# A change to a kernel

A Trainium2 kernel in raw Bass. Each change is traced through the code before it is run; then its result is given, and at the end why.

## The inputs

From the reference program:

~~~python
kernel_name = 'mk_decoder_preln_d2_seqx_r8_9673e3'
~~~

The reference program's inputs, by name, type and shape:

~~~text
x: float32 [32, 64, 256]
ctx_512: float32 [32, 64, 64]
L0_attn_Wq: float32 [256, 256]
L0_attn_Wk: float32 [256, 256]
L0_attn_Wv: float32 [256, 256]
L0_attn_Wp: float32 [256, 256]
L0_ffn_gate_w: float32 [64, 256]
L0_ffn_gu_w: float32 [64, 128, 256]
L0_ffn_dp_w: float32 [64, 256, 64]
L0_ffn_sh_gate_w: float32 [64, 256]
L0_ffn_sh_up_w: float32 [64, 256]
L0_ffn_sh_down_w: float32 [256, 64]
L0_ffn_sh_gate1_w: float32 [1, 256]
L1_attn_w_project: float32 [768, 256]
L1_attn_w_out: float32 [256, 256]
L1_xattn_Wq: float32 [2048, 256]
L1_xattn_w_kc_q: float32 [16, 128, 192]
L1_xattn_w_kc_kv: float32 [16, 128, 64]
L1_xattn_W_qr: float32 [16, 192, 64]
L1_xattn_W_kr: float32 [16, 64, 64]
L1_xattn_Wo: float32 [256, 2048]
L1_ffn_gate_w: float32 [256, 768]
L1_ffn_up_w: float32 [256, 768]
L1_ffn_down_w: float32 [768, 256]
L1_ffn_gate_scale: float32 [768]
L1_ffn_up_scale: float32 [768]
L1_ffn_down_scale: float32 [256]
~~~

## The kernel

This version passes the check below. Parts that the changes do not touch are left out, as marked.

~~~python
from collections import namedtuple
from contextlib import ExitStack
import concourse.bass as bass
from concourse import mybir
F32 = mybir.dt.float32
BF16 = mybir.dt.bfloat16
F16 = mybir.dt.float16
I32 = mybir.dt.int32
ALU = mybir.AluOpType
ACT = mybir.ActivationFunctionType
AX = mybir.AxisListType
P = 128
SEQ = 64
# ... lines 14 to 20 stand in the diff
KV = 8
CTX = 64
EXPERTS = 64
NE = EXPERTS + 2
PAIRS = NE // 2
WCOLS = 2 * DC * P + D
# ... lines 27 to 33 stand in the diff
DCQ = 192
EPS = 1e-5
ROUND = 1.5 * 2.0 ** 23
F8STEP = 1.5 * 2.0 ** 20
F8MIN = 2.0 ** -6
# ... lines 39 to 50 stand in the diff
l_q_ps l_q l_rope l_s_ps l_sub l_exp l_p l_pt_ps l_pt l_cT_ps l_cT l_o_ps
y_done out_stored
""".split()
Signals = namedtuple("Signals", SIGNALS)
STATS = (("bn", 6), ("mv", 2), ("ve", 1), ("rstd", 1), ("am", 1), ("sc", 1), ("dq", 1), ("c3", 3), ("mx", 48), ("mr", 48),
         ("rr", 48), ("rmax", 16), ("l", 32), ("rl", 32), ("m8", 8), ("nm", 1), ("sg", 1), ("a", 16), ("b", 16), ("c", 16))
Stats = namedtuple("Stats", [name for name, _ in STATS])
class Place:
    sem = last = i = None
# ... lines 60 to 83 stand in the diff
        cst = sb("cst", [P, C_END])
# ... lines 85 to 97 left out
        wsum = sb("wsum", [P, 16])
        wabs = wsum[:, 0:4]
# ... lines 100 to 129 stand in the diff
            at[0] += n
            return r
# ... lines 132 to 134 left out
        wout_s = region(P, DC * D).rearrange("p (c n) -> p c n", c=DC)
        fcols = 2 * DC * FFN + FC * D
# ... lines 137 to 153 stand in the diff
        wkckv_s = xT_hi[:, 0, :].bitcast(F32).rearrange("p (h n) -> p h n", h=HEADS)
        woT_s = sb("woT_pair", [P, 2, 2, D])
        DONE_B = BLOCKS * PAIRS
        block = ctx.enter_context(nc.Block())
        def b3(ap, n):
            return ap.unsqueeze(2).broadcast_to([ap.shape[0], ap.shape[1], n])
        def rep(ap, n):
            return ap.unsqueeze(1).broadcast_to([ap.shape[0], n, ap.shape[1]])
        def g16(ap, n):
            return ap.rearrange("p (h d) -> p h d", d=n)
        @block.sync
        def _(sp):
            for free in (S.h32, S.h_lo, S.s2_done):
                sp.sem_inc(free, 2)
            sp.sem_inc(S.acc_read, 1)
            sp.dma_start(cst[:], consts).then_inc(S.const_loaded, 16)
            sp.dma_start(mraw[:], maskb).then_inc(S.const_loaded, 16)
            sp.dma_start(l0raw, l0w).then_inc(S.l0_loaded, 16)
# ... lines 172 to 181 stand in the diff
            for dst, src in ((wproj_s, wproj), (wout_s, wout), (fsc, ffn_scale), (dsc, down_scale)):
                sp.dma_start(dst, src).then_inc(S.w1_loaded, 16)
            sp.dma_start(woT_s[:, 0], woT[:, 0]).then_inc(S.woT_even, 16)
            sp.dma_start(woT_s[:, 1], woT[:, 1]).then_inc(S.woT_odd, 16)
            for m in range(2, 8):
                sp.wait_ge(S.p_an_ps, m - 1)
                sp.dma_start(woT_s[:, m % 2], woT[:, m]).then_inc((S.woT_even, S.woT_odd)[m % 2], 16)
            sp.wait_ge(S.p_an_ps, 8)
            sp.dma_start(fraw, ffn_w).then_inc(S.f_loaded, 16)
            with sp.Fori(0, BLOCKS) as nb:
                sp.wait_ge(S.y_done, nb + 1)
                sp.dma_start(out[:, bass.ds(nb * TPB, TPB), :], x[:, bass.ds(nb * TPB, TPB), :]).then_inc(S.out_stored, 16)
            sp.wait_ge(S.out_stored, 16 * BLOCKS)
        @block.tensor
        def _(pe):
# ... lines 197 to 202 left out
            pe.wait_ge(S.consts_ready, 1)
            pe.wait_ge(S.prep, 1)
            pe.matmul(psW[0][:, 0:4], ones[:], wsum[:, 0:4], start=True, stop=True).then_inc(S.sums_ps, 1)
            pe.wait_ge(S.tern_ready, 1)
            def probs_T(u, exp_done, n, out_signal):
                pe.wait_ge(exp_done, n)
                transposes(psS[u], chunks(E[u], 8)).then_inc(out_signal, 1)
            with pe.Fori(0, TILES // SLOTS) as i:
                t = [SLOTS * i + u for u in slot]
                n = [SLOTS * i + (u + 1) for u in slot]
                for u in slot:
                    pe.wait_ge(S.a_xn, n[u])
# ... lines 215 to 218 left out
                for u in slot:
                    pe.wait_ge(S.a_xT, n[u])
# ... lines 221 to 246 left out
                for u in slot:
                    pe.wait_ge(S.a_yn, n[u])
                    transposes(psW[u], chunks(qkv[u], 2)).then_inc(S.a_yT_ps, 1)
# ... lines 250 to 254 left out
                for u in slot:
                    pe.wait_ge(S.x_xn, n[u])
                    pe.wait_ge(S.x_kv, n[u])
                    transposes(psW[u], chunks(xn[u], 2) + chunks(E[u], 2)).then_inc(S.x_opT_ps, 1)
# ... lines 259 to 264 stand in the diff
                                last = pe.matmul(psS[u][64 * b:64 * b + 64, 512 * r:512 * r + 512],
# ... lines 266 to 268 left out
                        last.then_inc((S.x_s_ps0, S.x_s_ps1)[c], 1)
                    for u in slot:
                        probs_T(u, (S.x_exp0, S.x_exp1)[c], n[u], (S.x_pt_ps0, S.x_pt_ps1)[c])
                    for u in slot:
                        pe.wait_ge((S.x_pt0, S.x_pt1)[c], n[u])
# ... lines 274 to 280 stand in the diff
                        last.then_inc((S.x_y_ps0, S.x_y_ps1)[c], 1)
                for u in slot:
                    pe.wait_ge(S.m_xn, n[u])
                    transposes(psW[u], chunks(xn[u], 2)).then_inc(S.m_xT_ps, 1)
                for u in slot:
                    pe.wait_ge(S.m_xT, n[u])
                    for c in range(DC):
# ... lines 288 to 305 stand in the diff
                pe.wait_ge(S.rwx_ready, g + 1)
# ... lines 307 to 310 left out
                last.then_inc(S.gu_ps, 1)
# ... lines 312 to 324 stand in the diff
                expert_in(nb, 0, 0)
# ... lines 326 to 330 left out
                expert_in(nb, PAIRS - 1, 0)
# ... lines 332 to 337 stand in the diff
                if m:
# ... lines 339 to 470 left out
        def _(act):
            def copy(o, i, **kw):
                return act.activation(o, i, ACT.Copy, **kw)
            act.wait_ge(S.const_loaded, 32)
            def pt_copy(u, ps_done, n, out_signal):
                act.wait_ge(ps_done, n)
                copy(PT[u].rearrange("p m q -> p (m q)"), psS[u]).then_inc(out_signal, 1)
            def values_bd(u, src, dst):
                for b in range(2):
                    for j in range(2):
# ... lines 481 to 505 stand in the diff
                    act.wait_ge(S.a_yT_ps, n[u])
                    copy(opT[u][:, 0:2].rearrange("p c q -> p (c q)"), psW[u][:, 0:256]).then_inc(S.a_yT, 1)
                for u in slot:
# ... lines 509 to 513 left out
                    for b in range(2):
                        for j in range(2):
                            last = copy(vbx[u][64 * j:64 * j + 64, b, :, j, :], c3[64 * b:64 * b + 64])
# ... lines 517 to 527 stand in the diff
                    act.wait_ge(S.m_xT_ps, n[u])
                    copy(opT[u][:, 0:2].rearrange("p c q -> p (c q)"), psW[u][:, 0:256]).then_inc(S.m_xT, 1)
# ... lines 530 to 534 left out
                for u in slot:
# ... lines 536 to 542 stand in the diff
                act.activation(b_sg[s], PS[:, 3 * s, :], ACT.Silu, scale=1.0 / WSCALE).then_inc(S.sg, 1)
# ... lines 544 to 550 stand in the diff
                expert_unit(nb, PAIRS - 1, 0)
            for m in range(8):
                act.wait_ge(S.p_g_ps, m + 1)
                copy(E[0][0:96, 0:256], PS[0:96, 0, 0:256]).then_inc(S.p_g, 1)
                act.wait_ge(S.p_t_ps, m + 1)
                copy(E[0][:, 256:384], PS[:, 1, 0:128]).then_inc(S.p_t, 1)
# ... lines 557 to 562 stand in the diff
                nl = [SLOTS * i + (u + 1) for u in slot]
                for u in slot:
                    act.wait_ge(S.a_xT_ps, n[u])
                    copy(opT[u][:, 0:2].rearrange("p c q -> p (c q)"), psW[u][:, 0:256]).then_inc(S.a_xT, 1)
                for u in slot:
                    act.wait_ge(S.a_qkv_ps, n[u])
                    copy(qkv[u][:, 0:D], psW[u][:, 0:D], scale=HD ** -0.5)
                    copy(qkv[u][:, D:3 * D], psW[u][:, D:3 * D]).then_inc(S.a_qkv, 1)
                for u in slot:
                    act.wait_ge(S.a_qkv, n[u])
# ... lines 573 to 582 stand in the diff
                    act.wait_ge(S.a_yT_ps, n[u])
                    copy(opT[u][:, 0:2].rearrange("p c q -> p (c q)"), psW[u][:, 0:256]).then_inc(S.a_yT, 1)
                for u in slot:
# ... lines 586 to 592 stand in the diff
                    last.then_inc(S.x_vbd, 1)
                    act.wait_ge(S.x_opT, n[u])
# ... lines 595 to 598 left out
                    act.wait_ge(S.l_q_ps, nl[u])
# ... lines 600 to 606 stand in the diff
                    act.wait_ge(S.l_cT_ps, nl[u])
                    copy(kq[u], psS[u]).then_inc(S.l_cT, 1)
                for u in slot:
                    act.wait_ge(S.m_xT_ps, n[u])
                    copy(opT[u][:, 0:2].rearrange("p c q -> p (c q)"), psW[u][:, 0:256]).then_inc(S.m_xT, 1)
# ... lines 612 to 616 left out
            with act.Fori(0, BLOCKS) as nb:
                for m in range(FC):
                    s = m % 2
                    act.wait_ge(S.gu_ps, nb * FC + (DONE_B + m + 1))
                    act.activation(b_sg[s], PS[:, 3 * s, :], ACT.Silu, scale=fsc[:, m:m + 1]).then_inc(S.sg, 1)
                    act.wait_ge(S.h32, nb * FC + (DONE_B + m + 3))
                    act.wait_ge(S.s2_done, nb * FC + (DONE_B + m + 1))
                    copy(b_hi[s], b_h[s]).then_inc(S.h_hi, 1)
        @block.gpsimd
        def _(pool):
            pool.memset(nhalf[:], -0.5)
# ... lines 628 to 640 stand in the diff
            pool.wait_ge(S.consts_ready, 1)
            def rsqrt(u, var, n, rstd):
                pool.wait_ge(var, n)
                pool.tensor_tensor(T[u].rstd, T[u].ve, nhalf[:], ALU.pow).then_inc(rstd, 1)
# ... lines 645 to 675 left out
            with pool.Fori(0, BLOCKS) as nb:
                pool.wait_ge(S.acc_read, nb + 1)
                spread_routing(nb, 0, 0)
                spread_routing(nb, 1, 1)
                with pool.Fori(0, (PAIRS - 3) // 2) as j:
                    for s in range(2):
                        pool.wait_ge(S.gu_ps, nb * PAIRS + 2 * j + (s + 1))
                        spread_routing(nb, 2 * j + (s + 2), s)
                        expert_lo(nb, 2 * j + s, s)
                pool.wait_ge(S.gu_ps, nb * PAIRS + (PAIRS - 2))
                spread_routing(nb, PAIRS - 1, 0)
                expert_lo(nb, PAIRS - 3, 0)
                expert_lo(nb, PAIRS - 2, 1)
# ... lines 689 to 696 stand in the diff
                nl = [SLOTS * i + (u + 1) for u in slot]
                for u in slot:
                    rsqrt(u, S.a_var, n[u], S.a_rstd)
                for u in slot:
                    pool.wait_ge(S.a_qkT, n[u])
# ... lines 702 to 721 left out
        def _(dve):
            at = Place()
            def step(ins):
                ins.then_inc(at.sem, 1)
                at.done += 1
            def mine():
                if at.done:
                    dve.wait_ge(at.sem, (SLOTS * at.steps) * at.i + (at.steps * at.u + at.done))
                else:
                    dve.wait_ge(at.last[0], (SLOTS * at.last[1]) * at.i + at.last[1] * (at.u + 1))
# ... lines 732 to 762 left out
            dve.wait_ge(S.pool_init, 1)
            def xt(t):
                return x[:, bass.ds(t, 1), :].rearrange("p a d -> p (a d)")
            def norm(t, var, rstd, xn_done=None, after=None):
                def moments(u, n, mine):
                    if after is not None:
                        dve.wait_ge(after, n)
                        dve.sem_inc(S.dve_passed, 1)
                    step(dve.bn_stats(T[u].bn, xt(t[u])))
                    mine()
                    dve.sem_inc(S.dve_passed, 1)
                    step(dve.bn_aggr(T[u].mv, T[u].bn))
                    mine()
# ... lines 776 to 782 stand in the diff
                        ins.then_inc(xn_done, 1)
                return (moments, 2), (apply, 1 if xn_done is None else 0)
            def less_max(scores, sub_done):
                def stage(u, n, mine):
# ... lines 787 to 793 stand in the diff
                    dve.wait_ge(S.m_hi, n)
                    for c in range(DC):
                        last = dve.tensor_tensor(xT_lo[:, c, bass.ds(t[u] * P, P)], opT[u][:, c], xT_hi[:, c, bass.ds(t[u] * P, P)], ALU.subtract)
                    if done is None:
                        step(last)
                    else:
                        last.then_inc(done, 1)
                return stage, 0 if done else 1
            with dve.Fori(0, TILES // SLOTS) as i:
                t = [SLOTS * i + u for u in slot]
# ... lines 804 to 810 stand in the diff
                    step(dve.reciprocal(T[u].sc, T[u].am))
# ... lines 812 to 820 stand in the diff
                    ps = g16(psW[u][:, 0:3 * D], HD)
                    Eq = E[u][:, 0:3 * D]
# ... lines 823 to 835 left out
                    step(dve.tensor_tensor(g16(Eq, HD), ps, b3(T[u].rr, HD), ALU.mult))
# ... lines 837 to 860 stand in the diff
                    mine()
# ... lines 862 to 878 left out
                def quantize_o(u, n, mine):
# ... lines 880 to 895 left out
                    dve.tensor_tensor(xt(t[u]), xt(t[u]), E[u][:, 0:D], ALU.add).then_inc(S.a_done, 1)
# ... lines 897 to 912 stand in the diff
                    dve.wait_ge(S.m_lg_ps, n)
# ... lines 914 to 923 left out
                def weigh(u, n, mine):
# ... lines 925 to 939 left out
                    mine()
# ... lines 941 to 953 stand in the diff
                dve.scalar_tensor_tensor(b_a[s], PS[:, 3 * s + 1, :], 1.0 / WSCALE, b_sg[s], ALU.mult, ALU.mult).then_inc(S.prod, 1)
# ... lines 955 to 967 stand in the diff
            dve.tensor_scalar(fexp, fexp, F8MIN, F8STEP, ALU.max, ALU.mult).then_inc(S.prep, 1)
            dve.wait_ge(S.prep, 14)
            dve.tensor_tensor(fraw, fraw, fexp, ALU.add).then_inc(S.prep, 1)
            dve.wait_ge(S.prep, 15)
            dve.tensor_tensor(fraw, fraw, fexp, ALU.subtract).then_inc(S.prep, 1)
# ... lines 973 to 975 left out
            dve.tensor_tensor(fw16, fraw, fexp, ALU.add).then_inc(S.f_ready, 1)
            with dve.Fori(0, TILES // SLOTS) as i:
                t = [SLOTS * i + u for u in slot]
                n = [SLOTS * i + (u + 1 + TILES) for u in slot]
# ... lines 980 to 986 stand in the diff
                    mine()
                    dve.wait_ge(S.a_y_ps, n)
                    dve.tensor_tensor(g16(qkv[u][:, 0:D], HD), g16(psW[u][:, 0:D], HD), b3(T[u].rl[:, 0:16], HD), ALU.mult).then_inc(S.a_yn, 1)
                def attn_o(u, n, mine):
                    dve.wait_ge(S.a_o_ps, n)
# ... lines 992 to 1002 stand in the diff
                stages(stage_steps["c"], i, n,
# ... lines 1004 to 1006 left out
            with dve.Fori(0, BLOCKS) as nb:
                for m in range(FC):
                    s = m % 2
                    dve.wait_ge(S.sg, nb * FC + (DONE_B + m + 1))
# ... lines 1011 to 1019 stand in the diff
        return np.ascontiguousarray(w.reshape(-1, 128, w.shape[1]).transpose(1, 0, 2))
# ... lines 1021 to 1037 left out
    maskb[:, SEQ:] = np.tile(np.eye(SEQ), (1, 2))
# ... lines 1039 to 1044 left out
    ew = np.zeros((P, PAIRS, WCOLS), f)
    ew[:, :, :2 * D] = gu.reshape(PAIRS, 2, 2, 64, DC, P).transpose(5, 0, 2, 4, 1, 3).reshape(P, PAIRS, 2 * D)
    ew[:, :, 2 * D:] = dp.reshape(PAIRS, 2, D, 64).transpose(1, 3, 0, 2).reshape(P, PAIRS, D)
    return dict(
        x_in=np.ascontiguousarray(a["x"].reshape(TILES, P, D).transpose(1, 0, 2)),
        ctx_in=np.ascontiguousarray(a["ctx_512"].reshape(TILES, P, CTX).transpose(1, 0, 2)),
# ... lines 1051 to 1057 stand in the diff
        wkcqT=np.ascontiguousarray(a["L1_xattn_w_kc_q"].reshape(HEADS, P, 2, 96).transpose(3, 0, 2, 1)),
# ... lines 1059 to 1078 left out
~~~

## The check

Each version is built for the chip and then run in the instruction-level simulator with its race detector on. The run must end, and the outputs must be finite and agree with the reference within bounds. A version can fail by a data race, a semaphore race, a deadlock, NaN or inf, wrong values, a read of memory that it has not written, or a refusal by the build. The simulator fills memory that was never written with NaN and refuses most reads of bytes that still belong to an earlier tile.

## Change 1, to the kernel above

~~~diff
--- before.py
+++ after.py
@@ -14,7 +14,7 @@
 D = 256
 DC = D // P
 TILES = 16
-SLOTS = 2
+SLOTS = 4
 HEADS = 16
 HD = D // HEADS
 XHD = 8
@@ -27,7 +27,6 @@
 BLOCK = 512
 BLOCKS = TILES * P // BLOCK
 TPB = BLOCK // P
-CHUNK = PAIRS * WCOLS // TILES
 WSCALE = 64.0
 FFN = 768
 FC = FFN // P
@@ -39,12 +38,12 @@
 F8OVER = 3.4028234e38 / 460.0
 C_ID, C_M16, C_M8, C_COS, C_SIN, C_DQ, C_END = 0, 128, 136, 144, 208, 272, 320
 SIGNALS = """
-x_loaded ctx_loaded const_loaded l0_loaded wchunk_loaded w_hi w_lo router_loaded woT_even woT_odd
+x_loaded ctx_loaded const_loaded l0_loaded pair_even pair_odd w_hi w_lo router_loaded woT_even woT_odd
 pool_init consts_ready prep sums_ps tern_ready
 a_var a_rstd a_xn a_xT_ps a_xT a_qkv_ps a_qkv a_vbd a_qkT_ps a_qkT a_kbd a_s_ps a_sub a_exp a_w
 a_pt_ps a_pt a_y_ps a_yn a_yT_ps a_yT a_o_ps a_done
 x_var x_rstd x_xn x_kv x_vbd x_opT_ps x_opT x_kbd x_s_ps0 x_sub0 x_exp0 x_pt_ps0 x_pt0 x_y_ps0
-x_s_ps1 x_sub1 x_exp1 x_pt_ps1 x_pt1 x_y_ps1 x_done
+x_s_ps1 x_half x_sub1 x_exp1 x_pt_ps1 x_pt1 x_y_ps1 x_done
 m_var m_rstd m_xn m_xT_ps m_xT m_hi m_lg_ps m_negmax m_exp m_done
 dve_passed pe_passed pool_passed gu_ps rwx_ready sg prod h32 h_hi h_lo s2_done acc_read
 p_loaded p_g_ps p_g p_t_ps p_t p_an_ps p_an f_loaded f_ready w1_loaded kvd_zero
@@ -60,24 +59,24 @@
     steps = done = u = 0
 def build(nc, x_in, ctx_in, consts, maskb, l0w, router, experts, wproj, wout, wqrT, wkrT, wkcqT, wq,
           wkckv, woT, ffn_w, ffn_scale, down_scale, out):
+    nc.disable_value_cache = True
     with ExitStack() as ctx:
         def sb(name, shape, dt=F32):
             return ctx.enter_context(nc.sbuf_tensor(name, shape, dt))
         S = Signals(*(ctx.enter_context(nc.semaphore(name)) for name in SIGNALS))
-        stage_steps = {ph: [ctx.enter_context(nc.semaphore(f"{ph}_steps{k}")) for k in range(c)] for ph, c in (("a", 18), ("c", 8))}
+        stage_steps = {ph: [ctx.enter_context(nc.semaphore(f"{ph}_steps{k}")) for k in range(c)] for ph, c in (("a", 19), ("c", 8))}
         PS = ctx.enter_context(nc.psum_tensor("PS", [P, 8, 512], F32))
-        psS = [PS[:, 4 * u:4 * u + 2, :].rearrange("p a n -> p (a n)") for u in range(SLOTS)]
-        psW = [PS[:, 4 * u + 2:4 * u + 4, :].rearrange("p a n -> p (a n)") for u in range(SLOTS)]
+        psS = psW = [PS[:, 2 * u:2 * u + 2, :].rearrange("p a n -> p (a n)") for u in range(SLOTS)]
         x = sb("x", [P, TILES, D])
         ctxs = sb("ctxs", [P, TILES, CTX])
         wreg = sb("wreg", [P, PAIRS * WCOLS])
-        w_hi = wreg[:, 0:PAIRS * WCOLS // 2].bitcast(F16)
-        w_lo = wreg[:, PAIRS * WCOLS // 2:].bitcast(F16)
+        w_hi = wreg[:].bitcast(F16)
+        w_lo = w_hi[:, WCOLS:]
         xT_hi = sb("xT_hi", [P, DC, TILES * P], F16)
         xT_lo = sb("xT_lo", [P, DC, TILES * P], F16)
         rw_hi = sb("rw_hi", [P, TILES, NE], F16)
         rw_lo = sb("rw_lo", [P, TILES, NE], F16)
-        wstage = sb("wstage", [P, CHUNK])
+        wstage = sb("wstage", [P, 2, WCOLS])
         tern = sb("tern", [P, DC, 3 * D], BF16)
         ternp = sb("ternp", [P, DC, D])
         rout = sb("rout", [P, DC, EXPERTS + 1])
@@ -100,30 +99,42 @@
         wmul = wsum[:, 4:8]
         wdq = wsum[:, 8:11]
         slot = range(SLOTS)
-        xn = [sb(f"xn{u}", [P, D]) for u in slot]
-        qi = [sb(f"qi{u}", [P, D], BF16) for u in slot]
-        qiT = [sb(f"qiT{u}", [P, DC, P], BF16) for u in slot]
-        qkv = [sb(f"qkv{u}", [P, 3 * D]) for u in slot]
-        opT = [sb(f"opT{u}", [P, 4, P]) for u in slot]
-        kbd = [sb(f"kbd{u}", [P, 2, 2, 8, SEQ]) for u in slot]
-        PT = [kbd[u][:, 0].rearrange("p b h s -> p (b h s)").rearrange("p (m q) -> p m q", q=P) for u in slot]
-        kq = [kbd[u][:, 1].rearrange("p b h s -> p (b h s)") for u in slot]
-        E = [sb(f"E{u}", [P, HEADS * SEQ]) for u in slot]
-        vbd = [sb(f"vbd{u}", [P, 2, 8, 2, HD]) for u in slot]
-        vbx = [sb(f"vbx{u}", [P, 2, KV, 2, XHD]) for u in slot]
-        st = [sb(f"st{u}", [P, 352]) for u in slot]
+        end = [PAIRS * WCOLS]
+        def per_slot(name, n):
+            parts = []
+            for u in slot:
+                if u < 2:
+                    parts.append(sb(f"{name}{u}", [P, n])[:])
+                else:
+                    end[0] -= n
+                    parts.append(wreg[:, end[0]:end[0] + n])
+            return parts
+        xn = per_slot("xn", D)
+        qi = [r.bitcast(BF16) for r in per_slot("qi", D // 2)]
+        qiT = [r.bitcast(BF16).rearrange("p (c q) -> p c q", c=DC) for r in per_slot("qiT", DC * P // 2)]
+        qkv = per_slot("qkv", 3 * D)
+        opT = [r.rearrange("p (c q) -> p c q", c=4) for r in per_slot("opT", 4 * P)]
+        kbd_flat = per_slot("kbd", 4 * 8 * SEQ)
+        kbd = [r.rearrange("p (c b h s) -> p c b h s", c=2, b=2, h=8) for r in kbd_flat]
+        PT = [r[:, 0:2 * 8 * SEQ].rearrange("p (m q) -> p m q", q=P) for r in kbd_flat]
+        kq = [r[:, 2 * 8 * SEQ:] for r in kbd_flat]
+        E = per_slot("E", HEADS * SEQ)
+        vbd_flat = per_slot("vbd", 2 * 8 * 2 * HD)
+        vbx_flat = per_slot("vbx", 2 * KV * 2 * XHD)
+        vbd = [r.rearrange("p (b m j d) -> p b m j d", b=2, m=8, j=2) for r in vbd_flat]
+        vbx = [r.rearrange("p (b m j d) -> p b m j d", b=2, m=KV, j=2) for r in vbx_flat]
+        st = per_slot("st", sum(n for _, n in STATS))
         def stat(u):
             ends = [sum(n for _, n in STATS[:k + 1]) for k in range(len(STATS))]
             return Stats(*(st[u][:, end - n:end] for end, (_, n) in zip(ends, STATS)))
         T = [stat(u) for u in slot]
-        kflat = [kbd[u][:].rearrange("p c b h s -> p (c b h s)") for u in slot]
-        b_sg = [kflat[u][:, 0:512] for u in slot]
-        b_a = [kflat[u][:, 512:1024] for u in slot]
-        b_h = [kflat[u][:, 1024:1536] for u in slot]
-        b_hi = [kflat[u][:, 1536:1792].bitcast(F16) for u in slot]
-        b_lo = [kflat[u][:, 1792:2048].bitcast(F16) for u in slot]
-        b_rw = [qkv[u][:, 0:512].bitcast(F16).rearrange("p (k a c) -> p k a c", k=2, a=TPB) for u in slot]
-        l0raw = w_lo[:, 0:4 * DC * D * 2].bitcast(F32).rearrange("p (m c n) -> p m c n", m=4, c=DC)
+        b_sg = [r[:, 0:512] for r in kbd_flat]
+        b_a = [r[:, 512:1024] for r in kbd_flat]
+        b_h = [r[:, 1024:1536] for r in kbd_flat]
+        b_hi = [r[:, 1536:1792].bitcast(F16) for r in kbd_flat]
+        b_lo = [r[:, 1792:2048].bitcast(F16) for r in kbd_flat]
+        b_rw = [r[:, 0:512].bitcast(F16).rearrange("p (k a c) -> p k a c", k=2, a=TPB) for r in qkv]
+        l0raw = wreg[:, 0:4 * DC * D].rearrange("p (m c n) -> p m c n", m=4, c=DC)
         at = [0]
         def region(parts, n):
             r = wreg[0:parts, at[0]:at[0] + n]
@@ -137,17 +148,18 @@
         fw16 = region(P, fcols // 2).bitcast(F16)
         fsc = region(P, 2 * FC)
         dsc = region(P, D)
+        kvd = [region(P, 512).rearrange("p (k b n) -> p k b n", k=2, b=2) for _ in slot]
+        assert at[0] <= end[0], (at[0], end[0])
         mark = at[0]
         wqrT_s = region(64, HEADS * DCQ).rearrange("p (h n) -> p h n", h=HEADS)
         wkrT_s = region(64, HEADS * CTX).rearrange("p (h n) -> p h n", h=HEADS)
         wkcqT_s = region(96, HEADS * 2 * P).rearrange("p (h c n) -> p h c n", h=HEADS, c=2)
         wq_s = region(P, HEADS * D).rearrange("p (h n) -> p h n", h=HEADS)
         assert at[0] <= PAIRS * WCOLS, at[0]
-        kvd = [region(P, 512).rearrange("p (k b n) -> p k b n", k=2, b=2) for _ in slot]
-        assert at[0] <= PAIRS * WCOLS, at[0]
         at[0] = mark
         fraw = region(P, fcols)
         fexp = region(P, fcols)
+        assert at[0] <= PAIRS * WCOLS, at[0]
         fw_g = fw16[:, 0:DC * FFN].rearrange("p (c n) -> p c n", c=DC)
         fw_u = fw16[:, DC * FFN:2 * DC * FFN].rearrange("p (c n) -> p c n", c=DC)
         fw_d = fw16[:, 2 * DC * FFN:].rearrange("p (m n) -> p m n", m=FC)
@@ -172,10 +184,14 @@
             sp.dma_start(x[:], x_in).then_inc(S.x_loaded, 16)
             sp.dma_start(ctxs[:], ctx_in).then_inc(S.ctx_loaded, 16)
             sp.dma_start(rout[:], router).then_inc(S.router_loaded, 16)
-            sp.dma_start(wstage[:], experts[:, 0, :]).then_inc(S.wchunk_loaded, 16)
-            with sp.Fori(0, TILES - 1) as t:
-                sp.wait_ge(S.w_lo, t + 1)
-                sp.dma_start(wstage[:], experts[:, t + 1, :]).then_inc(S.wchunk_loaded, 16)
+            for p in range(2):
+                sp.dma_start(wstage[:, p], experts[:, p, :]).then_inc((S.pair_even, S.pair_odd)[p], 16)
+            with sp.Fori(0, (PAIRS - 3) // 2) as j:
+                for s in range(2):
+                    sp.wait_ge(S.w_lo, 2 * j + (s + 1))
+                    sp.dma_start(wstage[:, s], experts[:, bass.ds(2 * j + (s + 2), 1), :].rearrange("p a n -> p (a n)")).then_inc((S.pair_even, S.pair_odd)[s], 16)
+            sp.wait_ge(S.w_lo, PAIRS - 2)
+            sp.dma_start(wstage[:, 0], experts[:, PAIRS - 1, :]).then_inc(S.pair_even, 16)
             sp.wait_ge(S.s2_done, 2 + BLOCKS * PAIRS)
             for dst, src in ((wqrT_s, wqrT), (wkrT_s, wkrT), (wkcqT_s, wkcqT), (wq_s, wq), (wkckv_s, wkckv)):
                 sp.dma_start(dst, src).then_inc(S.p_loaded, 16)
@@ -259,6 +275,8 @@
                 for c in range(DC):
                     for u in slot:
                         pe.wait_ge(S.x_kbd, n[u])
+                        if c:
+                            pe.wait_ge(S.x_half, n[u])
                         pe.sem_inc(S.pe_passed, 1)
                         for b in range(2):
                             for r in range(2):
@@ -274,7 +292,7 @@
                         pe.wait_ge(S.x_vbd, n[u])
                         for m in range(8):
                             for b in range(2):
-                                last = pe.matmul(psW[u][64 * b:64 * b + 64, P * c + 16 * m:P * c + 16 * m + 16],
+                                last = pe.matmul(psW[u][64 * b:64 * b + 64, 16 * m:16 * m + 16],
                                                  PT[u][:, m, 64 * b:64 * b + 64],
                                                  vbx[u][:, b, 4 * c + m // 2].rearrange("p j d -> p (j d)"),
                                                  start=True, stop=True)
@@ -288,18 +306,19 @@
                         last = pe.matmul(psW[u][:, 512:512 + EXPERTS + 1], opT[u][:, c], rout[:, c], start=(c == 0), stop=(c == DC - 1))
                     last.then_inc(S.m_lg_ps, 1)
             pe.wait_ge(S.m_done, TILES)
-            pe.wait_ge(S.w_lo, TILES)
-            pe.wait_ge(S.w_hi, TILES)
             pe.wait_ge(S.pool_init, 1)
             acc = [PS[:, 6 + k // 2, 256 * (k % 2):256 * (k % 2) + 256] for k in range(TPB)]
             def expert_in(nb, p, s):
                 g = nb * PAIRS + p
+                if isinstance(nb, int):
+                    pe.wait_ge(S.w_hi, p + 1)
+                    pe.wait_ge(S.w_lo, p + 1)
                 pe.wait_ge(S.h32, g + 1)
                 for h in range(2):
                     o = PS[:, 3 * s + h, :]
                     k = 0
                     for c in range(DC):
-                        w = p * WCOLS + (h * DC + c) * P
+                        w = p * (2 * WCOLS) + (h * DC + c) * P
                         for wt, xt in ((w_hi, xT_hi), (w_hi, xT_lo), (w_lo, xT_hi)):
                             pe.matmul(o, wt[:, bass.ds(w, P)], xt[:, c, bass.ds(nb * BLOCK, BLOCK)], start=(k == 0), stop=(k == 5))
                             k += 1
@@ -312,13 +331,13 @@
             def expert_out(nb, p, s):
                 pe.wait_ge(S.h_lo, nb * PAIRS + p + 3)
                 pe.wait_ge(S.h_hi, nb * PAIRS + p + 1)
-                w = p * WCOLS + 2 * DC * P
+                w = p * (2 * WCOLS) + 2 * DC * P
                 for tb in range(TPB):
                     for h, wt in ((b_hi, w_hi), (b_hi, w_lo), (b_lo, w_hi)):
                         last = pe.matmul(acc[tb], h[s][:, tb * P:tb * P + P], wt[:, bass.ds(w, D)],
                                          start=False, stop=False, skip_group_check=True)
                 last.then_inc(S.s2_done, 1)
-            with pe.Fori(0, BLOCKS) as nb:
+            def experts_block(nb):
                 pe.wait_ge(S.acc_read, nb + 1)
                 for k in range(2):
                     pe.matmul(PS[:, 6 + k, :], zeros[:, 0:P], zeros[:], start=True, stop=True, skip_group_check=True)
@@ -332,6 +351,9 @@
                 expert_out(nb, PAIRS - 3, 0)
                 expert_out(nb, PAIRS - 2, 1)
                 expert_out(nb, PAIRS - 1, 0)
+            experts_block(0)
+            with pe.Fori(1, BLOCKS) as nb:
+                experts_block(nb)
             pe.wait_ge(S.acc_read, BLOCKS + 1)
             pe.wait_ge(S.p_loaded, 16 * 5)
             for m in range(8):
@@ -481,25 +503,22 @@
                         last = copy(dst[64 * j:64 * j + 64, b, :, j, :], src[64 * b:64 * b + 64, :, j, :])
                 return last
             act.wait_ge(S.pool_init, 1)
+            act.wait_ge(S.ctx_loaded, 16)
             with act.Fori(0, TILES // SLOTS) as i:
                 t = [SLOTS * i + u for u in slot]
                 n = [SLOTS * i + (u + 1) for u in slot]
-                def split_hi(u):
-                    act.wait_ge(S.wchunk_loaded, SLOTS * 16 * i + 16 * (u + 1))
-                    copy(w_hi[:, bass.ds(t[u] * CHUNK, CHUNK)], wstage[:], scale=WSCALE).then_inc(S.w_hi, 1)
                 for u in slot:
                     act.wait_ge(S.a_xT_ps, n[u])
-                    copy(qiT[u][:].rearrange("p c q -> p (c q)"), psW[u].bitcast(BF16)[:, 0:DC * P]).then_inc(S.a_xT, 1)
+                    copy(qiT[u].rearrange("p c q -> p (c q)"), psW[u].bitcast(BF16)[:, 0:DC * P]).then_inc(S.a_xT, 1)
                 for u in slot:
                     act.wait_ge(S.a_qkv, n[u])
                     v = qkv[u][:, 2 * D:3 * D].rearrange("p (m j d) -> p m j d", j=2, d=HD)
                     values_bd(u, v, vbd[u]).then_inc(S.a_vbd, 1)
                     act.wait_ge(S.a_qkT_ps, n[u])
-                    copy(opT[u][:].rearrange("p c q -> p (c q)"), psW[u][:, 0:512]).then_inc(S.a_qkT, 1)
+                    copy(opT[u].rearrange("p c q -> p (c q)"), psW[u][:, 0:512]).then_inc(S.a_qkT, 1)
                 for u in slot:
                     act.wait_ge(S.a_sub, n[u])
-                    act.activation(E[u][:], E[u][:], ACT.Exp).then_inc(S.a_exp, 1)
-                split_hi(0)
+                    act.activation(E[u], E[u], ACT.Exp).then_inc(S.a_exp, 1)
                 for u in slot:
                     pt_copy(u, S.a_pt_ps, n[u], S.a_pt)
                 for u in slot:
@@ -517,11 +536,11 @@
                     last.then_inc(S.x_vbd, 1)
                 for u in slot:
                     act.wait_ge(S.x_opT_ps, n[u])
-                    copy(opT[u][:].rearrange("p c q -> p (c q)"), psW[u][:, 0:512]).then_inc(S.x_opT, 1)
+                    copy(opT[u].rearrange("p c q -> p (c q)"), psW[u][:, 0:512]).then_inc(S.x_opT, 1)
                 for c in range(DC):
                     for u in slot:
                         act.wait_ge((S.x_sub0, S.x_sub1)[c], n[u])
-                        act.activation(E[u][:], E[u][:], ACT.Exp).then_inc((S.x_exp0, S.x_exp1)[c], 1)
+                        act.activation(E[u], E[u], ACT.Exp).then_inc((S.x_exp0, S.x_exp1)[c], 1)
                     for u in slot:
                         pt_copy(u, (S.x_pt_ps0, S.x_pt_ps1)[c], n[u], (S.x_pt0, S.x_pt1)[c])
                 for u in slot:
@@ -536,7 +555,9 @@
                     act.wait_ge(S.m_negmax, n[u])
                     act.activation(E[u][:, 128:128 + EXPERTS], E[u][:, 0:EXPERTS], ACT.Exp, bias=T[u].nm)
                     act.activation(T[u].sg, E[u][:, EXPERTS:EXPERTS + 1], ACT.Exp, scale=-1.0).then_inc(S.m_exp, 1)
-                split_hi(1)
+            def split_hi(p, s):
+                act.wait_ge((S.pair_even, S.pair_odd)[s], 8 * (p - s) + 16)
+                copy(w_hi[:, bass.ds(p * (2 * WCOLS), WCOLS)], wstage[:, s], scale=WSCALE).then_inc(S.w_hi, 1)
             def expert_unit(nb, p, s):
                 g = nb * PAIRS + p
                 act.wait_ge(S.gu_ps, g + 1)
@@ -544,7 +565,17 @@
                 act.wait_ge(S.h32, g + 3)
                 act.wait_ge(S.s2_done, g + 1)
                 copy(b_hi[s], b_h[s]).then_inc(S.h_hi, 1)
-            with act.Fori(0, BLOCKS) as nb:
+            act.wait_ge(S.m_done, TILES)
+            split_hi(0, 0)
+            split_hi(1, 1)
+            with act.Fori(0, (PAIRS - 3) // 2) as j:
+                for s in range(2):
+                    split_hi(2 * j + (s + 2), s)
+                    expert_unit(0, 2 * j + s, s)
+            split_hi(PAIRS - 1, 0)
+            for p in range(PAIRS - 3, PAIRS):
+                expert_unit(0, p, p % 2)
+            with act.Fori(1, BLOCKS) as nb:
                 with act.Fori(0, (PAIRS - 1) // 2) as j:
                     for s in range(2):
                         expert_unit(nb, 2 * j + s, s)
@@ -557,6 +588,7 @@
                 act.wait_ge(S.p_an_ps, m + 1)
                 copy(A_w[:, :, P * m:P * m + P], PS[:, 2, 0:256].rearrange("p (c n) -> p c n", c=DC))
                 copy(N_w[:, m], PS[:, 3, 0:D]).then_inc(S.p_an, 1)
+            act.wait_ge(S.kvd_zero, 2 * SLOTS - 2)
             with act.Fori(0, TILES // SLOTS) as i:
                 t = [SLOTS * i + u for u in slot]
                 n = [SLOTS * i + (u + 1 + TILES) for u in slot]
@@ -573,10 +605,10 @@
                     v = qkv[u][:, 2 * D:3 * D].rearrange("p (m j d) -> p m j d", j=2, d=HD)
                     values_bd(u, v, vbd[u]).then_inc(S.a_vbd, 1)
                     act.wait_ge(S.a_qkT_ps, n[u])
-                    copy(opT[u][:].rearrange("p c q -> p (c q)"), psW[u][:, 0:512]).then_inc(S.a_qkT, 1)
+                    copy(opT[u].rearrange("p c q -> p (c q)"), psW[u][:, 0:512]).then_inc(S.a_qkT, 1)
                 for u in slot:
                     act.wait_ge(S.a_sub, n[u])
-                    act.activation(E[u][:], E[u][:], ACT.Exp).then_inc(S.a_exp, 1)
+                    act.activation(E[u], E[u], ACT.Exp).then_inc(S.a_exp, 1)
                 for u in slot:
                     pt_copy(u, S.a_pt_ps, n[u], S.a_pt)
                 for u in slot:
@@ -586,7 +618,6 @@
                     act.wait_ge(S.x_opT_ps, n[u])
                     copy(opT[u][:, 0:3].rearrange("p c q -> p (c q)"), psW[u][:, 0:384]).then_inc(S.x_opT, 1)
                 for u in slot:
-                    act.wait_ge(S.kvd_zero, 1)
                     for b in range(2):
                         for j in range(2):
                             last = copy(kvd[u][64 * j:64 * j + 64, 1, b, 64 * j:64 * j + 64], E[u][64 * b:64 * b + 64, 0:64])
@@ -600,7 +631,7 @@
                     copy(kq[u], psS[u]).then_inc(S.l_q, 1)
                 for u in slot:
                     act.wait_ge(S.l_sub, nl[u])
-                    act.activation(E[u][:], E[u][:], ACT.Exp).then_inc(S.l_exp, 1)
+                    act.activation(E[u], E[u], ACT.Exp).then_inc(S.l_exp, 1)
                 for u in slot:
                     pt_copy(u, S.l_pt_ps, nl[u], S.l_pt)
                 for u in slot:
@@ -628,13 +659,13 @@
             pool.memset(zeros[:], 0.0)
             pool.memset(ones[:], 1.0)
             for u in slot:
-                pool.memset(vbd[u][:], 0.0)
-                pool.memset(vbx[u][:], 0.0)
+                pool.memset(vbd_flat[u], 0.0)
+                pool.memset(vbx_flat[u], 0.0)
             pool.memset(rw_hi[:], 0.0)
-            last = pool.memset(rw_lo[:], 0.0)
-            last.then_inc(S.pool_init, 1)
+            pool.memset(rw_lo[:], 0.0).then_inc(S.pool_init, 1)
             pool.wait_ge(S.pool_init, 1)
             pool.wait_ge(S.const_loaded, 32)
+            pool.wait_ge(S.ctx_loaded, 16)
             pool.tensor_copy(ident_b[:], ident)
             pool.tensor_copy(mbias[:], mraw[:])
             pool.tensor_copy(ident_h[:], ident).then_inc(S.consts_ready, 1)
@@ -689,8 +720,10 @@
                 expert_lo(nb, PAIRS - 1, 0)
             pool.wait_ge(S.acc_read, BLOCKS + 1)
             for u in slot:
-                last = pool.memset(kvd[u], 0.0)
-            last.then_inc(S.kvd_zero, 1)
+                pool.memset(kvd[u], 0.0).then_inc(S.kvd_zero, 1)
+            pool.wait_ge(S.f_ready, 1)
+            for u in range(2, SLOTS):
+                pool.memset(vbd_flat[u], 0.0).then_inc(S.kvd_zero, 1)
             with pool.Fori(0, TILES // SLOTS) as i:
                 t = [SLOTS * i + u for u in slot]
                 n = [SLOTS * i + (u + 1 + TILES) for u in slot]
@@ -776,7 +809,7 @@
                     dve.tensor_scalar(T[u].ve, T[u].mv[:, 1:2], EPS, None, ALU.add).then_inc(var, 1)
                 def apply(u, n, mine):
                     dve.wait_ge(rstd, n)
-                    ins = dve.tensor_scalar(xn[u][:], xt(t[u]), T[u].mv[:, 0:1], T[u].rstd, ALU.subtract, ALU.mult)
+                    ins = dve.tensor_scalar(xn[u], xt(t[u]), T[u].mv[:, 0:1], T[u].rstd, ALU.subtract, ALU.mult)
                     if xn_done is None:
                         step(ins)
                     else:
@@ -787,7 +820,7 @@
                     dve.wait_ge(scores[0], scores[1][u])
                     step(dve.tensor_reduce(T[u].rmax, g16(psS[u], SEQ), AX.X, ALU.max))
                     mine()
-                    dve.tensor_tensor(g16(E[u][:], SEQ), g16(psS[u], SEQ), b3(T[u].rmax, SEQ), ALU.subtract).then_inc(sub_done, 1)
+                    dve.tensor_tensor(g16(E[u], SEQ), g16(psS[u], SEQ), b3(T[u].rmax, SEQ), ALU.subtract).then_inc(sub_done, 1)
                 return stage, 1
             def split_x(t, done):
                 def stage(u, n, mine):
@@ -804,7 +837,7 @@
                 n = [SLOTS * i + (u + 1) for u in slot]
                 def quantize_x(u, n, mine):
                     mine()
-                    step(dve.tensor_reduce(T[u].am, xn[u][:], AX.X, ALU.max, apply_absolute_value=True))
+                    step(dve.tensor_reduce(T[u].am, xn[u], AX.X, ALU.max, apply_absolute_value=True))
                     mine()
                     step(dve.tensor_scalar(T[u].am, T[u].am, EPS, None, ALU.max))
                     mine()
@@ -812,9 +845,9 @@
                     mine()
                     step(dve.tensor_scalar(T[u].sc, T[u].sc, 127.0, None, ALU.mult))
                     mine()
-                    step(dve.tensor_scalar(E[u][:, 0:D], xn[u][:], T[u].sc, ROUND, ALU.mult, ALU.add))
-                    mine()
-                    dve.tensor_scalar(qi[u][:], E[u][:, 0:D], ROUND, None, ALU.subtract).then_inc(S.a_xn, 1)
+                    step(dve.tensor_scalar(E[u][:, 0:D], xn[u], T[u].sc, ROUND, ALU.mult, ALU.add))
+                    mine()
+                    dve.tensor_scalar(qi[u], E[u][:, 0:D], ROUND, None, ALU.subtract).then_inc(S.a_xn, 1)
                     step(dve.tensor_scalar(T[u].c3, wdq, T[u].am, None, ALU.mult))
                 def quantize_qkv(u, n, mine):
                     w3 = [ap.rearrange("p (a h) -> p a h", a=3) for ap in (T[u].mx, T[u].mr, T[u].rr)]
@@ -837,24 +870,17 @@
                     mine()
                     step(dve.tensor_scalar(Eq, Eq, ROUND, ROUND, ALU.add, ALU.subtract))
                     mine()
-                    dve.tensor_tensor(g16(qkv[u][:], HD), g16(Eq, HD), b3(T[u].mx, HD), ALU.mult).then_inc(S.a_qkv, 1)
+                    dve.tensor_tensor(g16(qkv[u], HD), g16(Eq, HD), b3(T[u].mx, HD), ALU.mult).then_inc(S.a_qkv, 1)
                 def quantize_probs(u, n, mine):
                     dve.wait_ge(S.a_exp, n)
-                    step(dve.tensor_reduce(T[u].l[:, 0:16], g16(E[u][:], SEQ), AX.X, ALU.add))
-                    mine()
-                    step(dve.tensor_scalar(E[u][:], E[u][:], 127.0, ROUND, ALU.mult, ALU.add))
-                    mine()
-                    dve.tensor_scalar(E[u][:], E[u][:], ROUND, None, ALU.subtract).then_inc(S.a_w, 1)
+                    step(dve.tensor_reduce(T[u].l[:, 0:16], g16(E[u], SEQ), AX.X, ALU.add))
+                    mine()
+                    step(dve.tensor_scalar(E[u], E[u], 127.0, ROUND, ALU.mult, ALU.add))
+                    mine()
+                    dve.tensor_scalar(E[u], E[u], ROUND, None, ALU.subtract).then_inc(S.a_w, 1)
                     step(dve.tensor_scalar(T[u].l[:, 0:16], T[u].l[:, 0:16], 127.0, None, ALU.mult))
                     mine()
                     step(dve.reciprocal(T[u].rl[:, 0:16], T[u].l[:, 0:16]))
-                def split_lo(u):
-                    def stage(slot_, n_, mine):
-                        if slot_ == u:
-                            dve.wait_ge(S.w_hi, n_)
-                            dve.scalar_tensor_tensor(w_lo[:, bass.ds(t[u] * CHUNK, CHUNK)], wstage[:], WSCALE, w_hi[:, bass.ds(t[u] * CHUNK, CHUNK)],
-                                                     ALU.mult, ALU.subtract).then_inc(S.w_lo, 1)
-                    return stage
                 def quantize_y(u, n, mine):
                     s = T[u]
                     ps = g16(psW[u][:, 0:D], HD)
@@ -897,16 +923,22 @@
                 def cross_sum(c):
                     def stage(u, n, mine):
                         dve.wait_ge((S.x_exp0, S.x_exp1)[c], n)
-                        step(dve.tensor_reduce(T[u].l[:, 16 * c:16 * c + 16], g16(E[u][:], SEQ), AX.X, ALU.add))
+                        step(dve.tensor_reduce(T[u].l[:, 16 * c:16 * c + 16], g16(E[u], SEQ), AX.X, ALU.add))
                     return stage
-                def cross_out(u, n, mine):
-                    mine()
-                    step(dve.reciprocal(T[u].rl, T[u].l))
-                    mine()
-                    dve.wait_ge(S.x_y_ps1, n)
-                    step(dve.tensor_tensor(g16(E[u][:, 0:D], XHD), g16(psW[u][:, 0:D], XHD), b3(T[u].rl, XHD), ALU.mult))
-                    mine()
-                    dve.tensor_tensor(xt(t[u]), xt(t[u]), E[u][:, 0:D], ALU.add).then_inc(S.x_done, 1)
+                def cross_half(c):
+                    def stage(u, n, mine):
+                        mine()
+                        step(dve.reciprocal(T[u].rl[:, 16 * c:16 * c + 16], T[u].l[:, 16 * c:16 * c + 16]))
+                        mine()
+                        dve.wait_ge((S.x_y_ps0, S.x_y_ps1)[c], n)
+                        o = dve.tensor_tensor(g16(qkv[u][:, P * c:P * c + P], XHD), g16(psW[u][:, 0:P], XHD), b3(T[u].rl[:, 16 * c:16 * c + 16], XHD), ALU.mult)
+                        if c == 0:
+                            o.then_inc(S.x_half, 1)
+                        else:
+                            step(o)
+                            mine()
+                            dve.tensor_tensor(xt(t[u]), xt(t[u]), qkv[u][:, 0:D], ALU.add).then_inc(S.x_done, 1)
+                    return stage, 1 + c
                 def route(u, n, mine):
                     s = T[u]
                     lg, ex, rep8, sel = E[u][:, 0:64], E[u][:, 128:192], E[u][:, 256:320], E[u][:, 320:384]
@@ -941,13 +973,18 @@
                     dve.tensor_tensor(row[1], E[u][:, 128:193], row[0], ALU.subtract).then_inc(S.m_done, 1)
                 stages(stage_steps["a"], i, n,
                        *norm(t, S.a_var, S.a_rstd), (quantize_x, 6), (quantize_qkv, 8), less_max((S.a_s_ps, n), S.a_sub), (quantize_probs, 4),
-                       (split_lo(0), 0), (quantize_y, 8), (quantize_o, 7),
+                       (quantize_y, 8), (quantize_o, 7),
                        *norm(t, S.x_var, S.x_rstd, S.x_xn, S.a_done),
-                       less_max((S.x_s_ps0, n), S.x_sub0), (cross_sum(0), 1), less_max((S.x_s_ps1, n), S.x_sub1), (cross_sum(1), 1), (cross_out, 2),
-                       *norm(t, S.m_var, S.m_rstd, S.m_xn, S.x_done), split_x(t, None), (route, 4), (weigh, 7), (split_lo(1), 0))
+                       less_max((S.x_s_ps0, n), S.x_sub0), (cross_sum(0), 1), cross_half(0), less_max((S.x_s_ps1, n), S.x_sub1), (cross_sum(1), 1), cross_half(1),
+                       *norm(t, S.m_var, S.m_rstd, S.m_xn, S.x_done), split_x(t, None), (route, 4), (weigh, 7))
             acc = PS[:, 6:8, :].rearrange("p a n -> p (a n)")
             def rows(nb):
                 return x[:, bass.ds(nb * TPB, TPB), :].rearrange("p a d -> p (a d)")
+            def split_lo(p, s):
+                w = p * (2 * WCOLS)
+                dve.wait_ge(S.w_hi, p + 1)
+                dve.scalar_tensor_tensor(w_lo[:, bass.ds(w, WCOLS)], wstage[:, s], WSCALE, w_hi[:, bass.ds(w, WCOLS)],
+                                         ALU.mult, ALU.subtract).then_inc(S.w_lo, 1)
             def expert_unit(nb, p, s):
                 g = nb * PAIRS + p
                 dve.wait_ge(S.sg, g + 1)
@@ -955,13 +992,25 @@
                 dve.wait_ge(S.prod, g + 1)
                 dve.wait_ge(S.h_lo, g + 1)
                 dve.tensor_tensor(b_h[s], PS[:, 3 * s + 2, :], b_a[s], ALU.mult).then_inc(S.h32, 1)
-            with dve.Fori(0, BLOCKS) as nb:
+            def add_block(nb):
+                dve.wait_ge(S.s2_done, nb * PAIRS + (PAIRS + 2))
+                dve.scalar_tensor_tensor(rows(nb), acc, 1.0 / WSCALE, rows(nb), ALU.mult, ALU.add).then_inc(S.acc_read, 1)
+            split_lo(0, 0)
+            split_lo(1, 1)
+            with dve.Fori(0, (PAIRS - 3) // 2) as j:
+                for s in range(2):
+                    split_lo(2 * j + (s + 2), s)
+                    expert_unit(0, 2 * j + s, s)
+            split_lo(PAIRS - 1, 0)
+            for p in range(PAIRS - 3, PAIRS):
+                expert_unit(0, p, p % 2)
+            add_block(0)
+            with dve.Fori(1, BLOCKS) as nb:
                 with dve.Fori(0, (PAIRS - 1) // 2) as j:
                     for s in range(2):
                         expert_unit(nb, 2 * j + s, s)
                 expert_unit(nb, PAIRS - 1, 0)
-                dve.wait_ge(S.s2_done, nb * PAIRS + (PAIRS + 2))
-                dve.scalar_tensor_tensor(rows(nb), acc, 1.0 / WSCALE, rows(nb), ALU.mult, ALU.add).then_inc(S.acc_read, 1)
+                add_block(nb)
             dve.wait_ge(S.f_loaded, 16)
             dve.tensor_scalar(fexp.bitcast(I32), fraw.bitcast(I32), 0x7F800000, None, ALU.bitwise_and).then_inc(S.prep, 1)
             dve.wait_ge(S.prep, 13)
@@ -980,7 +1029,7 @@
                 nl = [SLOTS * i + (u + 1) for u in slot]
                 def sums(u, n, mine):
                     dve.wait_ge(S.a_exp, n)
-                    step(dve.tensor_reduce(T[u].l[:, 0:16], g16(E[u][:], SEQ), AX.X, ALU.add))
+                    step(dve.tensor_reduce(T[u].l[:, 0:16], g16(E[u], SEQ), AX.X, ALU.add))
                     mine()
                     step(dve.reciprocal(T[u].rl[:, 0:16], T[u].l[:, 0:16]))
                 def attn_y(u, n, mine):
@@ -992,11 +1041,11 @@
                     dve.tensor_tensor(xt(t[u]), xt(t[u]), psW[u][:, 512:768], ALU.add).then_inc(S.a_done, 1)
                 def latent_probs(u, n, mine):
                     dve.wait_ge(S.l_exp, nl[u])
-                    step(dve.tensor_reduce(T[u].l[:, 0:16], g16(E[u][:], SEQ), AX.X, ALU.add))
+                    step(dve.tensor_reduce(T[u].l[:, 0:16], g16(E[u], SEQ), AX.X, ALU.add))
                     mine()
                     step(dve.reciprocal(T[u].rl[:, 0:16], T[u].l[:, 0:16]))
                     mine()
-                    dve.tensor_tensor(g16(E[u][:], SEQ), g16(E[u][:], SEQ), b3(T[u].rl[:, 0:16], SEQ), ALU.mult).then_inc(S.l_p, 1)
+                    dve.tensor_tensor(g16(E[u], SEQ), g16(E[u], SEQ), b3(T[u].rl[:, 0:16], SEQ), ALU.mult).then_inc(S.l_p, 1)
                 def latent_o(u, n, mine):
                     dve.wait_ge(S.l_o_ps, nl[u])
                     dve.tensor_tensor(xt(t[u]), xt(t[u]), psW[u][:, 512:768], ALU.add).then_inc(S.x_done, 1)
@@ -1011,9 +1060,9 @@
                     dve.wait_ge(S.h_lo, nb * FC + (DONE_B + m + 1))
                     dve.scalar_tensor_tensor(b_h[s], PS[:, 3 * s + 1, :], fsc[:, FC + m:FC + m + 1], b_sg[s], ALU.mult, ALU.mult).then_inc(S.h32, 1)
                 dve.wait_ge(S.s2_done, nb * FC + (DONE_B + FC + 2))
-                dve.tensor_tensor(E[0][:].rearrange("p (a d) -> p a d", d=D), acc.rearrange("p (a d) -> p a d", d=D), rep(dsc, TPB), ALU.mult).then_inc(S.acc_read, 1)
+                dve.tensor_tensor(E[0].rearrange("p (a d) -> p a d", d=D), acc.rearrange("p (a d) -> p a d", d=D), rep(dsc, TPB), ALU.mult).then_inc(S.acc_read, 1)
                 dve.wait_ge(S.acc_read, nb + (BLOCKS + 2))
-                dve.tensor_tensor(rows(nb), rows(nb), E[0][:], ALU.add).then_inc(S.y_done, 1)
+                dve.tensor_tensor(rows(nb), rows(nb), E[0], ALU.add).then_inc(S.y_done, 1)
 def _layouts(a):
     import numpy as np
     def rows128(w):
@@ -1051,7 +1100,7 @@
         consts=consts, maskb=maskb,
         l0w=np.ascontiguousarray(np.stack([rows128(a[f"L0_attn_{k}"].T) for k in ("Wq", "Wk", "Wv", "Wp")], axis=1)),
         router=rows128(np.concatenate([a["L0_ffn_gate_w"], a["L0_ffn_sh_gate1_w"]]).T),
-        experts=ew.reshape(P, TILES, CHUNK),
+        experts=ew,
         wproj=rows128(a["L1_attn_w_project"].T), wout=rows128(a["L1_attn_w_out"].T),
         wqrT=np.ascontiguousarray(a["L1_xattn_W_qr"].transpose(2, 0, 1)),
         wkrT=np.ascontiguousarray(a["L1_xattn_W_kr"].transpose(2, 0, 1)),
~~~

### Trace

**Step 1, inventory.**
- SLOTS 2→4, so four trips per layer loop.
- CHUNK goes. wchunk_loaded becomes pair_even/pair_odd, x_half is new, and phase "a" gets 19 step semaphores. `disable_value_cache` is set.
- psS and psW become one list: slot u owns banks 2u and 2u+1.
- w_hi and w_lo interleave per pair, and wstage becomes [P, 2, WCOLS].
- per_slot puts slots 2 and 3 at the end of wreg. l0raw moves to wreg floats 0:2048. kvd moves below `mark`, one per slot.
- SP streams 33 pairs; PE, ACT and DVE split and consume them during expert block 0.
- cross_out becomes cross_half(0) and cross_half(1), with output in qkv.
- kvd_zero is counted to 6. Pool and ACT gain ctx_loaded waits. `[:]` is dropped on views.

**Step 2, wreg layout.** PAIRS is 33 and WCOLS is 2·2·128+256 = 768, so wreg has 25344 floats. STATS sums to 298. A slot takes 256+128+128+768+512+2048+1024+512+256+298 = 5930, and two take 11860, so end[0] = 13484. st3 starts at 13484, st2 at 13782, vbx at 14080, vbd at 14592, E3 at 15616, kbd3 at 17664; xn2 ends at 25344. l0raw ends at 2048, clear of them. The region lines for wproj and its neighbours are partly left out; the assertions guard them. With the shapes visible from use (A_w 2048, N_w 2048, wproj about 1536, wout 512, fw16 2304, fsc 12, dsc 256, kvd 2048), mark is near 10764. The prep weights add 12288, giving 23052, and fraw plus fexp end near 19980. SBUF demand outside wreg shrinks (st 352→298, wstage 1584→1536).

**Step 3, does one PSUM area serve both uses in layer 0?** Follow one slot.
- qi transposes are read by ACT before a_xT, for which PE waits before writing qkv. DVE reads qkv before a_qkv, which precedes the next transposes; ACT copies those before a_qkT, on which kbd and then the scores depend.
- less_max reads the scores before a_sub, then exp, a_w and the probability transposes follow. pt_copy signals a_pt before y is written. quantize_y ends in a_yn before the next transposes, a_yT precedes the o matmul, and a_done precedes x_xn.

Each overwrite follows its reader by data. Some PE waits are left out, but the signals form a serial chain.

**Step 4, the cross halves.** Without a new wait, the c=1 scores would overwrite y half 0. `if c: pe.wait_ge(S.x_half, n[u])` sits before them, and x_half is incremented by the DVE op that reads `psW[u][:, 0:P]`. PE writes `16 * m` for m 0..7, columns 0:128, which match that read and 16 heads of 8 in rl. less_max(1) rewrites E only after x_s_ps1, so after PE's c=0 transposes.

Is half 0 in qkv visible to the last add? The c=0 op is not a step. DVE later waits x_y_ps1, PE reached that only after x_half, so its completion is ordered. qkv's old readers (ACT values, PE transposes) finished before a_y_ps and a_o_ps. Steps are 1 and 2, matching `1 + c`.

**Step 5, step semaphores.** Nonzero stages: moments, apply, quantize_x, quantize_qkv, less_max, quantize_probs, quantize_y, quantize_o (8); moments (9); less, sum, half (12); less, sum, half (15); moments, split_x, route, weigh (19). This agrees with 19. `mine` scales by SLOTS, so trip 3, slot 3 comes out right.

**Step 6, trip to trip and bank 6/7.** Router logits are read by DVE in route before it can signal the next trip's a_xn. Slot 3 owns banks 6 and 7, also acc. PE waits m_done 16 before zeroing acc, and acc_read ≥ BLOCKS+1 before prep. Prep's last ACT reads are banks 2 and 3, now slot 1; formerly they were psW[0], the first loop target, so whatever wait preceded that write now precedes slot 1 too.

**Step 7, expert stream.** Stage s takes pairs 0 and 1. For j=0 SP waits w_lo 1 and 2 and loads pairs 2 and 3; j=7 waits 15 and 16, loading 16 and 17; j=14 waits 29 and 30, loading 30 and 31. Then w_lo 31 lets pair 32 replace pair 30. ACT waits 8(p−s)+16: 16 for p=0 and 1, 32 for 2 and 3, 272 for 32, which is 17·16. Each DMA semaphore has one transfer in flight, because w_lo follows w_hi, which follows the previous load. So the Trainium skill's DMA page warning about two transfers sharing a count does not bite.

**Step 8, a cycle in the stream?** split_hi(2) needs w_lo 1, given by the initial split_lo(0). DVE's split_lo(2) precedes unit 0; ACT's split_hi(2) precedes its Silu for unit 0. PE's pair 0 needs only w_hi 1 and w_lo 1. ACT unit 0 waits h32 ≥ 3, DVE unit 0's increment, before split_hi(3); DVE does split_lo(3) after that unit. split_hi(4) needs w_lo 3, already issued. At the end split 32 needs w_lo 31, set at j=14, s=0. Units 0..29 run in the loop and 30..32 after it. No cycle appears.

Indices: w_lo is 49920 wide and its last slice ends at 32·1536+768 = 49920, exact. Later blocks need no weight waits, since PE met them in block 0.

**Step 9, do splits hit slots 2 and 3?** Pair 17 covers floats 13056:13824, inside st3. ACT begins only after `act.wait_ge(S.m_done, TILES)`; DVE writes w_lo after w_hi. The last m_done follows all PE, ACT and Pool work of layer 0 on those buffers. Expert scratch uses s = 0, 1, in separate tensors. Pool's routing code is left out, but b_rw is built from routes that m_done publishes, later than cross_half's qkv reads.

**Step 10, layer 1 in the tail.** fraw and fexp lie over st, vbx, vbd, E and kbd of slots 2 and 3. DVE passed f_loaded, which followed p_an_ps 8, so PE's weight reads are over; its own fraw reads precede its slot writes in the queue. The Trainium skill's PSUM page calls VectorE's queue strict FIFO, and slots 0 and 1 step with waits before slot 2. Pool clears vbd 2 and 3 after f_ready. ACT waits kvd_zero ≥ 2·4−2 = 6: four kvd plus two vbd memsets, all of them. vbx is not used in layer 1's visible code, while slots 0 and 1 keep their vbd zeros. kvd lies below mark, so neither prep weights nor fraw touch it.

**Step 11, layer 1 PSUM and operands.** x_opT, l_q, scores, probabilities, l_cT and l_o follow one another by data; m_xT is copied before m_hi, for which split_x waits before the next a_xn. PE's waits there are left out. The new views are row slices with partition in dim 0, and bitcasts start on 4-byte words. Removed wchunk waits had only the split as user. Nothing printed refuses the operands.

**Step 12, weighing.** No fault is found. The riskiest new access is the c=1 scores over the half-0 output in shared banks, closed by `pe.wait_ge(S.x_half, n[u])`; second is slot 2/3 reuse over fexp, closed by `pool.wait_ge(S.f_ready, 1)` with the count 6. Residual doubt lies in the left-out Pool and PE lines. The forecast is a pass.

Verdict before the run: it passes the check (chance of passing: 77 in 100).

### Result

The version failed with a data race.

~~~text
RaceCondition: Single-core race (core 0)
READ(rout) without proper synchronization with prior op WRITE(rout) that updates router_loaded to 16, but this READ only waited on router_loaded >= 0. The prior op is SDMA packets on HWDGE queue of SP (qSPDynamicHW) engines 0,1,2,3,4,5,6,7,8,9,10,11,12,13,14,15 (#5 on engine 0).
Prior Instruction I-61 :  SP DMACopy out=[dt.float32@rout_set:[[130, 128], [1, 130]]] in=[dt.float32@router_dram_set:[[130, 128], [1, 130]]] queue=qSPDynamicHW mode=Copy oob_is_err=True cce_op=AluOpType.bypass single_packet=False ant_dge_precooked=True  update:S[router_loaded]+=16
Current Instruction I-1013 :  PE Matmult wait:S[m_xT]>=R[PE_tmp_1010] out=[dt.float32@PS_set+512:[[4096, 128], [1, 65]]] in=[dt.float32@rout_set:[[130, 128], [1, 65]], dt.float32@opT0_set:[[512, 128], [1, 128]]] start_tensor_calc=True stop_tensor_calc=False tile_size=(128, 128) tile_position=(0, 0) 
~~~

## Trying a fix

The message pairs SP's load of `rout`, which raises router_loaded to 16, with PE's first router matmul, whose own wait names m_xT; no wait on router_loaded reaches it. Before the change, ACT's `split_hi(0)` waited for wchunk_loaded before `pt_copy`. The first chunk followed `rout` on the SP queue, and each engine's semaphore write lands after its earlier data. Thus a_pt, and later m_xT, also carried the router load to PE. Removing that call from ACT's layer-0 loop set off the fault; the added ctx_loaded waits cover only an earlier transfer. PE needs completion of `rout` before its first router matmul. PE is its printed reader, so one direct wait before the loop suffices. ACT and Pool already have replacement waits for `ctxs`.

~~~diff
--- before.py
+++ after.py
@@ -221,4 +221,5 @@
             pe.matmul(psW[0][:, 0:4], ones[:], wsum[:, 0:4], start=True, stop=True).then_inc(S.sums_ps, 1)
             pe.wait_ge(S.tern_ready, 1)
+            pe.wait_ge(S.router_loaded, 16)
             def probs_T(u, exp_done, n, out_signal):
                 pe.wait_ge(exp_done, n)
~~~

The new wait places the whole `rout` transfer before every PE router read in all four trips. Its count is 16 because `rout` is loaded once. SP issues that load before any stream wait on w_lo, so no cycle arises. Memory and other counts stay the same. The remaining risk is a second hidden dependence on the removed wchunk_loaded wait, or a fault in slot reuse later in the run; a pass is likelier. Chance of passing: 76 in 100.

The patched version passed the check.

The run confirms that one wait on `router_loaded` cures the fault and that the check finds no second one; the patched version was not run on a chip. It is one 16-count wait before the loop, which is more order than the read needs: PE's loop now cannot start before `rout` has landed, so that overlap is given up. The wait could also stand directly before the router matmul, for instance after the printed `m_xT_ps` increments.

## Why change 1 failed

By the Trainium skill's DMA page, a semaphore increment lands only after every earlier write from its engine. Before the change, ACT waited for the first `wstage` load, issued after `rout` over the same 16 engines, and later in its own program order raised the signal that PE awaits. On a chip the read is equally unordered, though the long work before it makes stale data improbable.

The trace in hindsight. Step 11 went wrong: "Removed wchunk waits had only the split as user." It assumed that a wait protects only the bytes its own instruction touches. The removed wait also covered earlier loads on SP's queue. Step 12's "No fault is found" and its forecast rest on that assumption.

Asking who waits on `router_loaded` would have raised the question. Step 1 listed the added `ctx_loaded` waits, yet no step asked why they were needed. They are a hint, likely replacing another order lost with the same wait, and they stop one load short of `rout`.

Step 9 misplaces a range: floats 13056:13824 of pair 17 are not inside `st3` (13484:13782); they cover it and reach into `st2`. That slip does not touch the verdict.

To carry over. When a change removes or delays a wait on a DMA's semaphore, list the earlier loads on that issuing queue and check that each one's readers still come, directly or through a chain of signals, after a wait on that load or on a later load from the same queue that used all of its engines.
